# A change to a kernel

A Trainium2 kernel in Tile for eight cores. Each change is traced through the code before it is run; then its result is given, and at the end why.

## The inputs

From the reference program:

~~~python
kernel_name = 'mk_adaln_d1_jaxref_r4_e93ad5'
~~~

The reference program's inputs, by name, type and shape, before any split over the cores:

~~~text
L0_attn_x: bfloat16 [4, 1024, 256]
L0_attn_W_q: bfloat16 [256, 256]
L0_attn_b_q: bfloat16 [256]
L0_attn_W_k: bfloat16 [256, 256]
L0_attn_b_k: bfloat16 [256]
L0_attn_W_v: bfloat16 [256, 256]
L0_attn_b_v: bfloat16 [256]
L0_attn_W_o: bfloat16 [256, 256]
L0_attn_b_o: bfloat16 [256]
L0_ffn_in_proj_w: bfloat16 [768, 256]
L0_ffn_in_proj_b: bfloat16 [768]
L0_ffn_out_proj_w: bfloat16 [256, 256]
L0_ffn_out_proj_b: bfloat16 [256]
L0_ffn_ln1_g: bfloat16 [256]
L0_ffn_ln1_b: bfloat16 [256]
L0_ffn_ln2_g: bfloat16 [256]
L0_ffn_ln2_b: bfloat16 [256]
L0_ffn_wg: bfloat16 [256, 8]
L0_ffn_w1: bfloat16 [8, 256, 1024]
L0_ffn_b1: bfloat16 [8, 1024]
L0_ffn_w2: bfloat16 [8, 1024, 256]
L0_ffn_b2: bfloat16 [8, 256]
L0_c: bfloat16 [4, 256]
L0_wmod: bfloat16 [256, 1536]
~~~

## The kernel

This version passes the check below. Parts that the changes do not touch are left out, as marked.

~~~python
import numpy as np
from concourse import mybir
import concourse.bass as bass
F16 = mybir.dt.float16
BF = mybir.dt.bfloat16
F32 = mybir.dt.float32
ALU = mybir.AluOpType
ACTF = mybir.ActivationFunctionType
AX = mybir.AxisListType
LN2 = float(np.log(2.0))
def input_shard_spec():
    ab = ("core_a", "core_b")
    e8 = ("core_a", "core_b", "hbm")
    return {
        "L0_attn_x": (ab, None, None),
        "L0_attn_W_q": ("hbm", None),
        "L0_attn_W_k": ("hbm", None),
        "L0_attn_W_v": ("hbm", None),
        "L0_attn_b_q": ("hbm",),
        "L0_attn_b_v": ("hbm",),
        "L0_attn_W_o": (None, "hbm"),
        "L0_ffn_out_proj_w": (e8, None),
# ... lines 23 to 29 left out
def _tables():
    r = np.arange(128)
    i = r % 16
    th = 1.0 / 10000.0 ** ((i % 8) / 8.0)
# ... lines 34 to 36 left out
    rope = np.stack([cos, sin], 1).astype(np.float16)
    import ml_dtypes
    bf = ml_dtypes.bfloat16
    I = np.eye(128, dtype=np.float32)
    PA = np.zeros((128, 128), np.float32)
    PB = np.zeros((128, 128), np.float32)
# ... lines 43 to 77 left out
    rev = np.tile((8 - np.arange(8))[None, :], (128, 1)).astype(np.float32)
# ... lines 79 to 91 left out
def kernel(tc, ins, outs):
    nc = tc.nc
    out = outs[0]
    A = lambda n: ins["L0_attn_" + n]
    F = lambda n: ins["L0_ffn_" + n]
# ... lines 97 to 100 left out
    with es:
        sb = es.enter_context(tc.sbuf_pool(name="sb", bufs=1))
# ... lines 103 to 105 left out
        T = lambda shape, dt, name, tag=None: sb.tile(shape, dt, name=name, tag=tag or name)
        cnt = [0]
        BUFS = {"s": 2, "o": 1, "b0": 1, "b1": 1, "b2": 1}
        def PS(shape, dt=F32, tag="x"):
            cnt[0] += 1
            return ps.tile(shape, dt, name="ps%d" % cnt[0], tag=tag, bufs=BUFS[tag])
        LAT = 0.2
        te = {"PE": 0.0, "ACT": 0.0, "DVE": 0.0, "PL": 0.0}
        class Thread:
            def __init__(self, t=0.0, e=None):
                self.t, self.e = t, e
        th = [Thread()]
        def op(e, cost):
            x = th[0]
            s0 = max(te[e], x.t + (LAT if x.e != e else 0.0))
            te[e] = x.t = s0 + cost
            x.e = e
        def size(ap):
            n = 1
            for d in ap.shape[1:]:
                n *= d
            return n
        class Eng:
            def __init__(self, real, e):
                self.real, self.e = real, e
# ... lines 131 to 147 left out
        V, S, PL = Eng(nc.vector, "DVE"), Eng(nc.scalar, "ACT"), Eng(nc.gpsimd, "PL")
        memset_v, memset_p = nc.vector.memset, nc.gpsimd.memset
        area = [0.0]
        def mm(out, lhsT, rhs, **kw):
            n = size(rhs)
            tp = kw.get("tile_position")
            if tp is not None:
                n /= 2 if lhsT.shape[0] < 128 or lhsT.shape[1] == 64 else 4
            op("PE", max(n, 40) / 2300.0)
            area[0] += size(rhs) * lhsT.shape[0] * lhsT.shape[1] / 16384.0
            return nc.tensor.matmul(out, lhsT=lhsT, rhs=rhs, **kw)
        def tr(out, in_, ident):
            op("PE", 128 / 2300.0)
            area[0] += 128
            return nc.tensor.transpose(out, in_, ident)
        free = {"b0": 0.0, "b1": 0.0, "b2": 0.0}
        used = {}
        def bank(shape, dt=F32, hold=False):
            tag = min(free, key=lambda k: free[k])
            th[0].t = max(th[0].t, free.pop(tag))
            t = PS(shape, dt, tag)
            used[tag] = hold
            t_of[id(t)] = tag
            keepalive.append(t)
            return t
        t_of, keepalive = {}, []
        def release(t):
            tag = t_of[id(t)]
            used.pop(tag)
            free[tag] = th[0].t + LAT
        def release_step():
            for tag in [k for k, h in used.items() if not h]:
                used.pop(tag)
                free[tag] = th[0].t + LAT
        DBG = False
        warm = T([128, 512], BF, "warm")
        memset_v(warm[:], 0.0)
        S.preload_act_table_set("natural_log_exp_and_others")
        xt = T([128, 8, 256], BF, "xt")
        xv = A("x").rearrange("b (s p) d -> p (b s) d", p=128)
        dma = nc.sync.dma_start
        ccol = T([128, 2], BF, "ccol")
        bqk = T([128, 2], BF, "bqk")
        dma(out=ccol[:], in_=ins["L0_c"].rearrange("b (c p) -> p (b c)", p=128), allow_slow_non_contiguous=True)
        dma(out=xt[:, 0:2], in_=xv[:, 0:2])
        dma(out=xt[:, 2:4], in_=xv[:, 2:4])
        wmod = T([128, 2, 1536], BF, "wmod")
        wmv = ins["L0_wmod"].rearrange("(c p) o -> p c o", p=128)
        cbf = T([128, cbf_np.shape[1]], BF, "cbf")
        S.dma_start(out=cbf[:], in_=nc.inline_tensor(cbf_np, name="cbf_t")[:, :])
        S.dma_start(out=wmod[:, :, 0:512], in_=wmv[:, :, 0:512])
        wqkv = T([128, 3, 256], BF, "wqkv")
        for i, n in ((1, "W_k"), (0, "W_q"), (2, "W_v")):
            dma(out=wqkv[:, i], in_=A(n)[:, :])
        c16 = T([128, c16_np.shape[1]], F16, "c16")
        PL.dma_start(out=c16[:], in_=nc.inline_tensor(c16_np, name="c16_t")[:, :])
        PL.dma_start(out=bqk[:, 0:1], in_=A("b_q").rearrange("(c p) -> p c", p=128), allow_slow_non_contiguous=True)
        PL.dma_start(out=bqk[:, 1:2], in_=A("b_k").rearrange("(c p) -> p c", p=128), allow_slow_non_contiguous=True)
        c32 = T([128, 6], F32, "c32")
        PL.dma_start(out=c32[:], in_=nc.inline_tensor(c32_np, name="c32_t")[:, :])
        pid = PL.partition_id()
        rope = T([128, 2, 1024], F16, "rope")
        ropet = nc.inline_tensor(rope_np, name="rope_t")
        dma(out=rope[:, :, 0:512], in_=ropet[:, :, 0:512])
        dma(out=xt[:, 4:8], in_=xv[:, 4:8])
        dma(out=rope[:, :, 512:1024], in_=ropet[:, :, 512:1024])
        cbf2 = T([128, cbf2_np.shape[1]], BF, "cbf2")
        dma(out=cbf2[:], in_=nc.inline_tensor(cbf2_np, name="cbf2_t")[:, :])
        rowsB = T([32, 128], BF, "rowsB")
        rb = {}
        nrow = 0
        w1 = T([128, 2, 1024], BF, "w1")
        dma(out=w1[:], in_=F("w1").rearrange("e (c p) f -> p (e c) f", p=128))
        w2 = T([128, 8, 256], BF, "w2")
        dma(out=w2[:], in_=F("w2").rearrange("e (c p) d -> p (e c) d", p=128))
        for n, ap, k in (("eb1", F("b1"), 8), ("eb2", F("b2"), 2)):
            dma(out=rowsB[nrow:nrow + k], in_=ap.rearrange("o (c p) -> (o c) p", p=128))
            rb[n] = nrow
            nrow += k
        for n, ap, k in (("b_o", A("b_o"), 2), ("b_v", A("b_v"), 1), ("g1", F("ln1_g"), 2), ("b1n", F("ln1_b"), 2),
                         ("g2", F("ln2_g"), 2), ("b2n", F("ln2_b"), 2), ("opb", F("out_proj_b"), 2),
                         ("ipb", F("in_proj_b"), 6)):
            dma(out=rowsB[nrow:nrow + k], in_=ap.rearrange("(c p) -> c p", p=128))
            rb[n] = nrow
            nrow += k
        xsS = T([128, 8, 256], BF, "xsS")
        xsv = A("x")[0].rearrange("(g r q) d -> g q r d", g=4, r=8)
        for g in range(4):
            dma(out=xsS[32 * g:32 * g + 32], in_=xsv[g])
        dma(out=wmod[:, :, 512:1536], in_=wmv[:, :, 512:1536])
        wo = T([128, 2, 128], BF, "wo")
        dma(out=wo[:], in_=A("W_o").rearrange("(c p) d -> p c d", p=128))
        opl = T([32, 256], BF, "opl")
        dma(out=opl[:], in_=F("out_proj_w")[:, :])
        ipl = T([96, 256], BF, "ipl")
        PL.dma_start(out=ipl[0:64], in_=F("in_proj_w")[bass.ds(pid * 64, 64)])
        PL.dma_start(out=ipl[64:96], in_=F("in_proj_w")[bass.ds(pid * 32 + 512, 32)])
        isc = T([96, 1], F32, "isc")
        PL.dma_start(out=isc[:], in_=nc.inline_tensor(isc_np, name="isc_t")[bass.ds(pid, 1)].rearrange("o p -> p o"), allow_slow_non_contiguous=True)
        tabL = T([128, 2, 256], BF, "tabL")
        dma(out=tabL[:, 0], in_=F("ln1_g").rearrange("(a f) -> a f", a=1).to_broadcast([128, 256]))
        dma(out=tabL[:, 1], in_=F("ln1_b").rearrange("(a f) -> a f", a=1).to_broadcast([128, 256]))
        wg = T([128, 2, 8], BF, "wg")
        dma(out=wg[:], in_=F("wg").rearrange("(c p) e -> p c e", p=128))
        c16b = T([128, c16b_np.shape[1]], F16, "c16b")
# ... lines 253 to 255 left out
        PL.dma_start(out=ltm[:], in_=ltt[bass.ds(pid, 1)].rearrange("o p e -> p (o e)"))
        Ib = cbf[:, 0:128]
        PA, PB = cbf[:, 128:256], cbf[:, 256:384]
# ... lines 259 to 285 left out
        def wqkv_T(c):
            wp = PS([128, 5, 128], BF, "b%d" % c)
            for i, P_, k_ in ((1, PA, 2), (1, PB, 3), (0, PA, 0), (0, PB, 1), (2, Ib, 4)):
                tr(wp[:, k_], wqkv[:, i, c * 128:(c + 1) * 128], P_)
            S.copy(out=wT[:, c], in_=wp[:])
        def warmup(n):
            wps = PS([128, 512], tag="b2")
            for _ in range(n):
                mm(wps[:], lhsT=warm[:, 0:128], rhs=warm[:], start=True, stop=True)
        def rstd(mv, n, tag):
            r = wk.tile([128, n], F32, name="rstd_" + tag)
            S.activation(out=r[:], in_=mv[:, :, 1], func=ACTF.Ln, bias=epsb[:])
            S.activation(out=r[:], in_=r[:], func=ACTF.Exp, scale=-0.5)
            return r
        def neg_mr(mv, r, n, tag):
            nm = wk.tile([128, n], F32, name="nmr_" + tag)
            V.scalar_tensor_tensor(out=nm[:], in0=mv[:, :, 0], scalar=-1.0, in1=r[:], op0=ALU.mult, op1=ALU.mult)
            return nm
        QT = T([128, 1024], F16, "QT")
        KT = T([128, 1024], F16, "KT")
        KM = [T([128, 1024], F16, "KE"), T([128, 1024], F16, "KO")]
        QM = [T([128, 1024], F16, "QE"), T([128, 1024], F16, "QO")]
        hT = T([128, 2, 1024], F16, "hT")
        sqs = [T([128, 2, 512], BF, "sq0"), T([128, 2, 512], BF, "sq1")]
        abq = [[T([128, 2, 512], F16, "ab%d%d" % (c, k)) for k in range(2)] for c in range(2)]
# ... lines 311 to 313 left out
        def ln_stats(c):
            t0 = 4 * c
            st = wk.tile([128, 4, 6], F32, name="bst")
            mv = mvs[c]
            for i in range(4):
                V.bn_stats(out=st[:, i], in_=xt[:, t0 + i])
                if i:
                    V.bn_aggr(out=mv[:, i - 1], in_=st[:, i - 1])
            V.bn_aggr(out=mv[:, 3], in_=st[:, 3])
        def ln_apply(c, r, nm, eng):
            t0 = 4 * c
            for i in range(4):
                eng[i].tensor_scalar(out=xns[c][:, i], in0=xt[:, t0 + i], scalar1=r[:, i:i + 1], scalar2=nm[:, i:i + 1],
                                     op0=ALU.mult, op1=ALU.add)
        def h_trans(c, d, act, tag=None):
            tp = PS([128, 512], F16, tag) if tag else bank([128, 512], F16)
            for i in range(4):
                tr(tp[:, i * 128:(i + 1) * 128], xns[c][:, i, d * 128:(d + 1) * 128], I16)
            cs = slice(c * 512, (c + 1) * 512)
            if act:
                S.activation(out=hT[:, d, cs], in_=tp[:], func=ACTF.Identity, scale=ca1[:, d:d + 1], bias=modc[:, d:d + 1])
            else:
                V.tensor_scalar(out=hT[:, d, cs], in0=tp[:], scalar1=ca1[:, d:d + 1], scalar2=modc[:, d:d + 1], op0=ALU.mult, op1=ALU.add)
        def proj(c, qk, j, lo=0, hi=512, tag=None, act=False, sq=None, first=False):
            ab = abq[c][qk]
            cs = slice(c * 512 + lo, c * 512 + hi)
            pq = PS([128, 512], tag=tag) if tag else bank([128, 512])
            for d in range(2):
                mm(pq[:, lo:hi], lhsT=wT[:, d, 2 * qk + j], rhs=hT[:, d, cs], start=(d == 0), stop=(d == 1))
            bcol = bAB[:, 2 * qk + j:2 * qk + j + 1]
            if first:
                with Off("sqf"):
                    S.activation(out=sqs[c][:, qk, lo:hi], in_=pq[:, lo:hi], func=ACTF.Square, bias=bcol)
                sq = None
            if act:
                S.activation(out=ab[:, j, lo:hi], in_=pq[:, lo:hi], func=ACTF.Identity, bias=bcol)
            else:
                V.tensor_scalar(out=ab[:, j, lo:hi], in0=pq[:, lo:hi], scalar1=bcol, scalar2=None, op0=ALU.add)
            if sq == "act":
                S.activation(out=sqs[c][:, qk, lo:hi], in_=pq[:, lo:hi], func=ACTF.Square, bias=bcol)
            elif sq is not None:
                sq.tensor_tensor(out=sqs[c][:, qk, lo:hi], in0=ab[:, 0, lo:hi], in1=ab[:, 0, lo:hi], op=ALU.mult)
        def rot(c, qk, lo=0, hi=512):
            ab = abq[c][qk]
            cs = slice(c * 512 + lo, c * 512 + hi)
            V.tensor_tensor(out=ab[:, :, lo:hi], in0=ab[:, :, lo:hi], in1=rope[:, :, cs], op=ALU.mult)
            V.tensor_tensor(out=(KT if qk else QT)[:, cs], in0=ab[:, 0, lo:hi], in1=ab[:, 1, lo:hi], op=ALU.add)
        def knorms(c, tag=None):
            kp = PS([128, 512], tag=tag) if tag else bank([128, 512])
            mm(kp[:], lhsT=knorm, rhs=sqs[c][:, 1], start=True, stop=True)
            V.tensor_reduce(out=kmx[:, c:c + 1], in_=kp[:], axis=AX.X, op=ALU.max)
            V.tensor_scalar(out=kmc[c][:], in0=kmx[:, 0:1], scalar1=kmx[:, 1:2], scalar2=510.0, op0=ALU.max, op1=ALU.max)
        def kmask(c, e, act=False):
            cs = slice(c * 512, c * 512 + 512)
            if act:
                S.activation(out=KM[e][:, cs], in_=KT[:, cs], func=ACTF.Identity, scale=c32[:, e:e + 1], bias=c32[:, 2 + e:3 + e])
            else:
                V.tensor_scalar(out=KM[e][:, cs], in0=KT[:, cs], scalar1=c32[:, e:e + 1], scalar2=c32[:, 2 + e:3 + e],
                                op0=ALU.mult, op1=ALU.add)
        Us = [T([128, 512], F32, "U0"), T([128, 512], F32, "U1")]
        def qnorms(c, lo, hi=512, tag=None):
            qp_ = PS([128, 512], tag=tag) if tag else bank([128, 512])
            mm(qp_[:, lo:hi], lhsT=qnorm, rhs=sqs[c][:, 0, lo:hi], start=True, stop=True)
            U = Us[c]
            S.activation(out=U[:, lo:hi], in_=qp_[:, lo:hi], func=ACTF.Ln, bias=tiny[:], scale=kmc[c][:])
            S.activation(out=U[:, lo:hi], in_=U[:, lo:hi], func=ACTF.Exp, scale=0.5)
        def qshift(c, e, lo, hi=512):
            us = slice(c * 512 + lo, c * 512 + hi)
            V.scalar_tensor_tensor(out=QM[e][:, us], in0=Us[c][:, lo:hi], scalar=c32[:, 4 + e:5 + e], in1=QT[:, us],
                                   op0=ALU.mult, op1=ALU.add)
        def vproj(c, act, tag=None):
            t0 = 4 * c
            vp = PS([128, 4, 128], tag=tag) if tag else bank([128, 4, 128])
            for i in range(4):
                for d in range(2):
                    mm(vp[:, i], lhsT=hT[:, d, (t0 + i) * 128:(t0 + i + 1) * 128], rhs=wT[:, d, 4], start=(d == 0), stop=(d == 1))
            vv = vp[:].rearrange("p s (h i) -> p s h i", i=16)
            if act:
                S.copy(out=Vp[:, t0:t0 + 4, :, 0:16], in_=vv)
            else:
                V.tensor_copy(out=Vp[:, t0:t0 + 4, :, 0:16], in_=vv)
        def prep0():
# ... lines 396 to 409 left out
            for o in range(4):
                for c in range(2):
                    mm(mp[:, o:o + 1], lhsT=wmod[:, c, o * 128:(o + 1) * 128], rhs=silu[:, c:c + 1], start=(c == 0), stop=(c == 1))
            for i in range(2):
                for j, P_ in enumerate((PA, PB)):
# ... lines 415 to 421 left out
            h_trans(0, 1, True, "b1")
            ln_stats(1)
            proj(0, 1, 0, tag="b2", act=True, sq="act")
            r1n[0] = rstd(mvs[1], 4, "c")
            proj(0, 1, 1, tag="o")
            proj(0, 0, 0, 256, 512, tag="b0", act=True, sq="act")
            proj(0, 0, 1, 256, 512, tag="b1")
            nm1 = neg_mr(mvs[1], r1n[0], 4, "c")
            ln_apply(1, r1n[0], nm1, [PL, PL, PL, PL])
            rot(0, 1)
            knorms(0, tag="b2")
            kmask(0, 0, True)
            kmask(0, 1, False)
            qnorms(0, 256, tag="b0")
            rot(0, 0, 256, 512)
            qshift(0, 0, 256)
            qshift(0, 1, 256)
            vproj(0, True, tag="o")
            warmup(5)
        r1n = {}
        ev = {}
        class Off:
            def __init__(self, name):
                self.name = name
            def __enter__(self):
                self.old = th[0]
                th[0] = Thread(self.old.t, self.old.e)
            def __exit__(self, *a):
                ev[self.name] = th[0].t
                th[0] = self.old
        def dep(*names):
            th[0].t = max([th[0].t] + [ev[n] + LAT for n in names])
        def prep1():
            h_trans(1, 0, False)
            h_trans(1, 1, True)
            done.add("hT1")
            yield 1
            proj(1, 1, 0, sq="act", first=True)
            ev["sqk"] = th[0].t
            yield 1
            proj(1, 0, 0, 0, 256, sq="act", first=True)
            yield 1
            knorms(1)
            with Off("kmc"):
                pass
            yield 1
            proj(1, 0, 1, 0, 256)
            rot(1, 0, 0, 256)
            yield 1
            dep("kmc")
            qnorms(1, 0, 256)
            qshift(1, 0, 0, 256)
            qshift(1, 1, 0, 256)
            done.add("q1")
        def prep1q():
            proj(1, 0, 0, 256, 512, act=le(), sq="act")
            yield 1
            proj(1, 0, 1, 256, 512, act=le())
            rot(1, 0, 256, 512)
            yield 1
            qnorms(1, 256, 512)
            qshift(1, 0, 256)
            qshift(1, 1, 256)
            done.add("q2")
        def le():
            return te["ACT"] < te["DVE"]
        def prep1k():
            proj(1, 1, 1, act=le())
            yield 0
            rot(1, 1)
            kmask(1, 0, le())
            kmask(1, 1)
            yield 1
            vproj(1, le())
            done.add("k1")
        done = set()
        mpb = T([128, 8, 4], F32, "mpb")
        def exact_rows(tp):
            for ti in range(2):
                t = 2 * tp + ti
                md = mpad[:, ti].rearrange("p (j c) -> p j c", c=16)
                nb = (t + 2) // 2
                for j in range(4):
                    rs = slice(32 * j, 32 * j + 32)
                    for b in range(nb):
                        s0 = 256 * b
                        n = min(256, 128 * (t + 1) - s0)
                        sp = bank([128, 2, 256])
                        for k, e in enumerate((1, 0)):
                            mm(sp[:, k, 0:n], lhsT=QT[rs, t * 128:(t + 1) * 128], rhs=KM[e][rs, s0:s0 + n], start=(k == 0), stop=False,
                               tile_position=(32 * j, 0), skip_group_check=True)
                        if b == nb - 1:
                            mm(sp[:, :, n - 128:n], lhsT=Ib, rhs=m0m.unsqueeze(1).to_broadcast([128, 2, 128]), start=False, stop=True, skip_group_check=True)
                        dst = md[:, 2 * j:2 * j + 2, 0] if nb == 1 else mpb[:, 2 * j:2 * j + 2, b]
                        V.tensor_reduce(out=dst, in_=sp[:, :, 0:n], axis=AX.X, op=ALU.max, negate=True)
                        yield 1
                if nb > 1:
                    V.tensor_reduce(out=md[:, :, 0], in_=mpb[:, :, 0:nb], axis=AX.X, op=ALU.min)
            mt = bank([128, 2, 128], F16)
            for t in range(2):
                tr(mt[:, t], mpad[:, t], I16)
            us = slice(256 * tp, 256 * tp + 256)
            for e in range(2):
                V.scalar_tensor_tensor(out=QM[e][:, us], in0=mt[:].rearrange("p a b -> p (a b)"), scalar=c32[:, 2 + e:3 + e],
                                       in1=QT[:, us], op0=ALU.mult, op1=ALU.add)
        def prep_exact():
            proj(0, 0, 0, 0, 256)
            yield 1
            proj(0, 0, 1, 0, 256)
            rot(0, 0, 0, 256)
            yield 1
            yield from exact_rows(0)
            done.add("exact")
        xr = T([128, 8, 256], BF, "xr")
        msg = T([128, 512], F16, "msg")
        allM = T([128, 8, 512], F16, "allM")
        tabs = T([128, 6, 256], F16, "tabs")
        bBt, G2t, B2t, CBt, SBt, SBO = (tabs[:, k] for k in range(6))
        G1t, B1t = tabL[:, 0], tabL[:, 1]
        colB = T([128, 32], F32, "colB")
        colBh = T([128, 32], BF, "colBh")
        rowA = T([12, 8, 128], F16, "rowA")
        tabD = nc.dram_tensor("tabD", [4, 12, 128], F16)
# ... lines 545 to 549 left out
        def bc(col, n=128):
            return col.to_broadcast([128, n])
        def bcast(outs_, src, pattern, how, name=None):
            with tc.collective(replica_groups=G8, shared_outs=[outs_], sems=1) as cc:
                (r,) = cc.sems
                inc = cc.remote_dma_broadcast_einops(outs_, src, remote_sem=r, **{how: pattern})
                cc.wait_inc(r, inc, acquire=[outs_])
            if name:
                ev[name] = max(te["PL"], th[0].t) + 4.0
        def early_exchange():
            bcast(xr[:], xsS[:], "R p S c -> S p R c", "rearrange")
        def evac(out, in_):
            if te["ACT"] + (0.0 if phase[0] else 0.4) < te["DVE"]:
                S.copy(out=out, in_=in_)
            else:
                V.tensor_copy(out=out, in_=in_)
        phase = [0]
        def side_w():
            cp = bank([128, 32], BF)
            tr(cp[:, 0:nrow], rowsB[0:nrow], Ib[0:nrow, 0:nrow])
            V.tensor_copy(out=colB[:, 0:nrow], in_=cp[:, 0:nrow])
            V.tensor_copy(out=colBh[:, 0:nrow], in_=cp[:, 0:nrow])
            done.add("colB")
            yield 1
            w1T = T([128, 8, 256], BF, "w1T")
            for hf in range(2):
                tp = bank([128, 4, 256], BF)
                for f in range(4):
                    for d in range(2):
                        tr(tp[:, f, d * 128:(d + 1) * 128], w1[:, d, (hf * 4 + f) * 128:(hf * 4 + f + 1) * 128], Ib)
                evac(w1T[:, hf * 4:hf * 4 + 4], tp[:])
                yield 1
            for d in range(2):
                wp = bank([128, 256])
                for f in range(8):
                    mm(wp[:], lhsT=w1T[:, f, d * 128:(d + 1) * 128], rhs=w2[:, f], start=(f == 0), stop=(f == 7))
                evac(wsend[:, 256 * d:256 * d + 256], wp[:])
                yield 1
            bp = bank([128, 2])
            for d in range(2):
                for f in range(8):
                    mm(bp[:, d:d + 1], lhsT=w2[:, f, d * 128:(d + 1) * 128], rhs=colBh[:, rb["eb1"] + f:rb["eb1"] + f + 1],
                       start=(f == 0), stop=(f == 7))
            V.tensor_tensor(out=wsend[:, 512:514], in0=bp[:], in1=colB[:, rb["eb2"]:rb["eb2"] + 2], op=ALU.add)
            bcast(wall[:], wsend[:], "R p f -> S p R f", "repeat", "wall")
            yield 1
            dep("wall")
            yield 1
            bt = bank([8, 2, 128], F16)
            for c in range(2):
                tr(bt[:, c], wall[:, :, 512 + c], I16)
            V.tensor_copy(out=b12r[:], in_=bt[:].rearrange("p a b -> p (a b)"))
            done.add("wall")
        def side_m():
            mp = bank([128, 8])
            for o in range(8):
                for c in range(2):
                    mm(mp[:, o:o + 1], lhsT=wmod[:, c, (o + 4) * 128:(o + 5) * 128], rhs=silu[:, c:c + 1], start=(c == 0), stop=(c == 1))
            V.tensor_copy(out=modB[:], in_=mp[:])
            yield 0
            ga = T([128, 2, 2], F32, "ga")
            lo, ge = T([128, 2, 2], F32, "lo"), T([128, 2, 2], F32, "ge")
            src = modB[:].rearrange("p (a b) -> p a b", b=2)[:, 0::3]
            PL.tensor_scalar(out=lo[:], in0=src, scalar1=-0.25, scalar2=None, op0=ALU.min)
            PL.tensor_scalar(out=ga[:], in0=src, scalar1=0.25, scalar2=None, op0=ALU.max)
            PL.tensor_scalar(out=ge[:], in0=src, scalar1=0.0, scalar2=None, op0=ALU.is_ge)
            PL.tensor_tensor(out=ga[:], in0=ga[:], in1=lo[:], op=ALU.subtract)
            PL.tensor_tensor(out=ga[:], in0=ga[:], in1=ge[:], op=ALU.mult)
            PL.tensor_tensor(out=ga[:], in0=ga[:], in1=lo[:], op=ALU.add)
            wos = T([128, 2, 128], F16, "wos")
            for o in range(2):
                PL.tensor_scalar(out=wos[:, o], in0=wo[:, o], scalar1=ga[:, 0, o:o + 1], scalar2=None, op0=ALU.mult)
            ips, ops = T([96, 256], F16, "ips"), T([32, 256], F16, "ops")
            PL.tensor_scalar(out=ips[:], in0=ipl[:], scalar1=isc[:], scalar2=None, op0=ALU.mult)
            PL.tensor_copy(out=ops[:], in_=opl[:])
            R = T([128, 12], F16, "R")
            for k, (a_, n) in enumerate(((0, "b_o"), (1, "g2"), (1, "b2n"))):
                PL.tensor_tensor(out=R[:, 2 * k:2 * k + 2], in0=ga[:, a_], in1=colB[:, rb[n]:rb[n] + 2], op=ALU.mult)
            PL.tensor_scalar(out=R[:, 6:8], in0=modB[:, 4:6], scalar1=1.0, scalar2=None, op0=ALU.add)
            PL.tensor_copy(out=R[:, 8:10], in_=modB[:, 2:4])
            PL.tensor_tensor(out=R[:, 10:12], in0=modB[:, 2:4], in1=colB[:, rb["opb"]:rb["opb"] + 2], op=ALU.add)
            PL.tensor_scalar(out=bq2[:], in0=colB[:, rb["ipb"]:rb["ipb"] + 2], scalar1=0.125, scalar2=None, op0=ALU.mult)
            yield 1
            tp = bank([128, 512], F16)
            for d in range(2):
                tr(tp[:, 96 * d:96 * d + 96], ips[:, 128 * d:128 * d + 128], I16[0:96, 0:96])
                tr(tp[:, 192 + 32 * d:224 + 32 * d], ops[:, 128 * d:128 * d + 128], I16[0:32, 0:32])
                tr(tp[:, 256 + 128 * d:384 + 128 * d], wos[:, d], I16)
            evac(msg[:], tp[:])
            bcast(allM[:], msg[:], "R p f -> S p R f", "repeat", "msg")
            yield 1
            rp = bank([12, 128], F16)
            tr(rp[:], R[:], I16)
            rowS = T([12, 128], F16, "rowS")
            evac(rowS[:], rp[:])
            bcast(rowA[:], rowS[:], "R p f -> S p R f", "repeat", "rows")
            nc.sync.dma_start(out=tabD[:].rearrange("l k f -> k l f"), in_=rowA[:, 0::2])
            for l in range(4):
                nc.sync.dma_start(out=tabs[32 * l:32 * l + 32].rearrange("p k f -> p (k f)"),
                                  in_=tabD[l].rearrange("k f -> (k f)").rearrange("(a f) -> a f", a=1).to_broadcast([32, 1536]))
            ev["tabs"] = ev["rows"] + 4.0
            done.add("side")
        OT = T([128, 1024], F16, "OT")
        OA = [T([128, 8, 32], F16, "OA%d" % g) for g in range(4)]
        OD = {}
        class Pair:
            def __init__(self, t0, st):
                self.t0, self.st = t0, st
                t1 = t0 + 256
                self.w = t1 - max(t0, 128 * st)
                self.q0 = t1 - self.w
                diag = 128 * st >= t0
                self.pre, self.post = diag and t0 == 0, diag and t0 != 0
                self.first, self.last = st == 0, st == t1 // 128 - 1
                self.S, self.P = [None, None], [None, None]
            def scores(self, k):
                Sx = self.S[k] = PS([128, 2, 2, 256], tag="s")
                for e in range(2):
                    for j in (2 * k, 2 * k + 1):
                        rs = slice(32 * j, 32 * j + 32)
                        mm(Sx[:, j % 2, e, 0:self.w], lhsT=KM[e][rs, self.st * 128:(self.st + 1) * 128], rhs=QM[e][rs, self.q0:self.q0 + self.w],
                           start=(e == 0 or not self.pre), stop=not self.pre, tile_position=(32 * j, 0), skip_group_check=True)
                if self.pre:
                    for j in range(2):
                        mm(Sx[:, j, :, 0:128], lhsT=Ib, rhs=caus.unsqueeze(1).to_broadcast([128, 2, 128]), start=False, stop=True, skip_group_check=True)
            def exp(self, k):
                w = self.w
                P_ = self.P[k] = pp.tile([128, 2, 2, w], BF, name="P")
                S.activation(out=P_[:].rearrange("p a b c -> p (a b) c"), in_=self.S[k][:, :, :, 0:w].rearrange("p a b c -> p (a b) c"),
                             func=ACTF.Exp, scale=0.25)
                if self.post:
                    with Off("mask"):
                        pd = P_[:, :, :, 0:128].rearrange("p a b c -> p (a b) c")
                        V.tensor_tensor(out=pd, in0=pd, in1=tri01.unsqueeze(1).to_broadcast([128, 4, 128]), op=ALU.mult)
            def pv(self):
                if self.first:
                    OD[self.t0] = PS([128, 2, 256], F32, "o")
                od = OD[self.t0]
                for e in range(2):
                    for j in range(4):
                        mm(od[32 * j:32 * j + 32, e, 256 - self.w:256], lhsT=Vp[:, self.st, 2 * j + e],
                           rhs=self.P[j // 2][:, j % 2, e], start=(self.first and e == 0), stop=self.last,
                           tile_position=(0, 32 * j), skip_group_check=True)
        def norm(t0):
            g = t0 // 256
            tt = wk.tile([128, 2, 8, 32], F32, name="tt")
            rc = wk.tile([128, 2, 8], F32, name="rc")
            on = wk.tile([128, 8, 2, 16], F16, name="on")
            V.transpose(out=tt[:].rearrange("p a b c -> p (a b c)"), in_=OD[t0][:].rearrange("p a b -> p (a b)"))
            V.tensor_scalar(out=rc[:], in0=tt[:, :, :, 16], scalar1=1e-36, scalar2=None, op0=ALU.max)
            if t0:
                V.tensor_reduce(out=dmn[:, g:g + 1], in_=rc[:].rearrange("p a b -> p (a b)"), axis=AX.X, op=ALU.min)
            V.reciprocal(out=rc[:], in_=rc[:])
            for e in range(2):
                V.tensor_tensor(out=on[:, :, e], in0=tt[:, e, :, 0:16], in1=rc[:, e].unsqueeze(2).to_broadcast([128, 8, 16]), op=ALU.mult)
            V.transpose(out=OT[:, t0:t0 + 256], in_=on[:].rearrange("p a b c -> p (a b c)"))
            V.tensor_scalar(out=OT[:, t0:t0 + 256], in0=OT[:, t0:t0 + 256], scalar1=colB[:, rb["b_v"]:rb["b_v"] + 1], scalar2=None, op0=ALU.add)
            bcast(OA[g][:], OT[:, t0:t0 + 256].rearrange("p (s c) -> p s c", s=8), "R p S c -> S p R c", "rearrange", "OA%d" % g)
            done.add("OA%d" % g)
        class Fill:
            def __init__(self):
                self.q = []
            def add(self, gen, ok=None, need=1, t=0.0, low=False):
                self.q.append([gen, ok, need, Thread(t), low])
            def run(self, n):
                gen, ok, need, t, low = self.q[n]
                old = th[0]
                th[0] = t
                r = next(gen, "end")
                release_step()
                th[0] = old
                if r == "end":
                    self.q.pop(n)
                else:
                    self.q[n][2] = 1 if r is None else r
            def able(self, n):
                gen, ok, need, t, low = self.q[n]
                return need <= len(free) and (ok is None or ok())
            def wait(self, n):
                need, t = self.q[n][2:4]
                f = sorted(free.values())
                return max([t.t] + ([f[need - 1]] if need else [])) + LAT - te["PE"]
            def step(self, slack=0.15):
                for n in range(len(self.q)):
                    if self.able(n) and self.wait(n) <= slack and not (self.q[n][4] and te["DVE"] > te["PE"] + 0.6):
                        self.run(n)
                        return True
                return False
            def force(self):
                c = [(self.wait(n), n) for n in range(len(self.q)) if self.able(n)]
                assert c, [(x[0].__name__, x[2]) for x in self.q]
                w, n = c[0]
                t0 = te["PE"]
                while not phase[0] and te["PE"] < t0 + w - 0.3 and dummy(256):
                    pass
                self.run(n)
            def until(self, *labels):
                while not all(l in done for l in labels):
                    if not self.step():
                        self.force()
        def dummy(n):
            if not free:
                return False
            tag = min(free, key=lambda k: free[k])
            if free[tag] > te["PE"]:
                return False
            t = PS([128, 512], F32, tag)
            th[0] = Thread(te["PE"], "PE")
            mm(t[:, 0:n], lhsT=warm[:, 0:128], rhs=warm[:, 0:n], start=True, stop=True)
            free[tag] = te["PE"] + LAT
            return True
        def attention(chunks, fill, need):
            pairs = [Pair(t0, st) for t0 in chunks for st in range((t0 + 256) // 128)]
            tiles = [(i, k) for i in range(len(pairs)) for k in range(2)]
            ends = {-2: 0.0, -1: 0.0}
            def scores(n):
                i, k = tiles[n]
                if k == 0:
                    fill.until(*need.get((pairs[i].t0, pairs[i].st), ()))
                th[0] = Thread(ends[n - 2], "ACT")
                pairs[i].scores(k)
                return th[0].t
            a0 = area[0]
            def quota(n):
                return a0 + 1600 * ends[n]
            rdy = scores(0)
            pend = None
            for n, (i, k) in enumerate(tiles):
                p = pairs[i]
                th[0] = Thread(rdy, "PE")
                p.exp(k)
                ends[n] = th[0].t
                if pend is not None and k == 0:
                    th[0] = Thread(te["PE"] - 0.3, "PE")
                    norm(pend)
                    pend = None
                if n + 1 < len(tiles):
                    rdy = scores(n + 1)
                if k == 1 and i > 0:
                    th[0] = Thread(ends[n - 2], "ACT")
                    pairs[i - 1].pv()
                    if pairs[i - 1].last:
                        pend = pairs[i - 1].t0
                if DBG:
                    print("W", n, round(ends[n], 1), round(area[0] - a0 - 1600 * ends[n]), tiles[n], {k: round(v, 1) for k, v in te.items()}, [(x[0].__name__, round(x[3].t, 1)) for x in fill.q][:7])
                while te["PE"] < ends[n] - 0.1 and area[0] < quota(n) and (fill.step() or (te["PE"] < ends[n] - 0.3 and dummy(256))):
                    pass
            th[0] = Thread(ends[len(tiles) - 1], "ACT")
            pairs[-1].pv()
            norm(pairs[-1].t0)
        y1k = T([128, 4, 256], F16, "y1k")
        y1T = T([128, 4, 2, 128], F16, "y1T")
# ... lines 802 to 804 left out
        ohT = T([8, 4, 128], F16, "ohT")
        s2b = {}
        def s2t(g, name, shape, dt):
            if (g, name) not in s2b:
                s2b[g, name] = T(shape, dt, "%s_%d" % (name, g))
            return s2b[g, name]
        def stage2(g):
            t = lambda name, shape, dt: s2t(g, name, shape, dt)
            dep("OA%d" % g, "msg", "tabs")
            yield 1
            if "x1s" not in s2b:
                s2b["x1s"] = T([128, 4, 256], F32, "x1s", "w1T")
            x1s = s2b["x1s"]
            X = bank([128, 256], hold=True)
            mm(X[:], lhsT=I16, rhs=bBt, start=True, stop=False, skip_group_check=True)
            for k in range(3):
                for l in range(4):
                    mm(X[32 * l:32 * l + 32, :], lhsT=Ib[:, 32 * g:32 * g + 32] if k == 0 else OA[g][:, 2 * l + k - 1],
                       rhs=xr[:, 2 * l] if k == 0 else allM[:, 2 * l + k - 1, 256:512], start=False, stop=(k == 2), tile_position=(0, 32 * l), skip_group_check=True)
            st, mv = t("st", [128, 6], F32), t("mv", [128, 1, 2], F32)
            V.bn_stats(out=st[:], in_=X[:])
# ... lines 826 to 833 left out
            h2, hmO = t("h2", [128, 256], F16), t("hmO", [128, 256], F16)
            with Off("hmO%d" % g):
                PL.tensor_tensor(out=hmO[:], in0=hm[:], in1=SBO, op=ALU.add)
            V.tensor_tensor(out=h2[:], in0=hm[:], in1=SBt, op=ALU.add)
            with Off("x1s%d" % g):
                V.tensor_tensor(out=x1s[:, g], in0=X[:], in1=B2t, op=ALU.add)
            release(X)
            yield 1
# ... lines 842 to 894 left out
            PT = t("PT", [128, 2, 2, 128], F16)
# ... lines 896 to 905 left out
            Y = bank([128, 256], hold=True)
# ... lines 907 to 923 left out
                V.tensor_scalar(out=y1T[:, g, c], in0=tp[:, c], scalar1=colB[:, rb["g1"] + c:rb["g1"] + c + 1],
                                scalar2=colB[:, rb["b1n"] + c:rb["b1n"] + c + 1], op0=ALU.mult, op1=ALU.add)
# ... lines 926 to 942 left out
        ohd = nc.dram_tensor("ohd", [4, 1024], F16)
        def moe(g, k):
            t = lambda name, shape, dt: s2t(g, name, shape, dt)
            dlt, ex, gs = t("dlt", [128, 8], F32), t("ex", [128, 8], F32), t("gs", [128, 1], F32)
            th[0].t = te["DVE"]
            ot_ = bank([8, 128], F16)
            tr(ot_[:], oh[:, g], I16)
            V.tensor_copy(out=ohT[:, g], in_=ot_[:])
            yield 0
            with Off("gate%d" % g):
                S.activation(out=ex[:], in_=dlt[:], func=ACTF.Exp, accum_out=gs[:])
                V.reciprocal(out=gate[:, g:g + 1], in_=gs[:])
            if k is not None:
                nc.sync.dma_start(out=ohd[g].rearrange("(e t) -> e t", e=8), in_=ohT[:, g])
                nc.sync.dma_start(out=Gs[k][:].rearrange("p e t -> p (e t)"), in_=ohd[g].rearrange("(a f) -> a f", a=1).to_broadcast([128, 1024]))
                th[0].t += 5.0
                yield 0
            for hf in range(2):
                if k is not None:
                    G = Gs[k][:, 4 * hf:4 * hf + 4]
                else:
                    yield 1
                    G = bank([128, 4, 128])
                    for e in range(4):
                        mm(G[:, e], lhsT=bc(oh[:, g, 4 * hf + e:4 * hf + e + 1]), rhs=I16, start=True, stop=True)
                    G = G[:]
                V.tensor_tensor(out=ym[:, g, 4 * hf:4 * hf + 4], in0=y1T[:, g].unsqueeze(1).to_broadcast([128, 4, 2, 128]),
                                in1=G.unsqueeze(2).to_broadcast([128, 4, 2, 128]), op=ALU.mult)
                if k is not None:
                    yield 0
            done.add("ym%d" % g)
        ET = mybir.EngineType
# ... lines 975 to 981 left out
        def counts():
            V.tensor_reduce(out=dmm[:], in_=dmn[:], axis=AX.X, op=ALU.min)
            V.tensor_scalar(out=fl8[:], in0=dmm[:].to_broadcast([128, 8]), scalar1=3e-30, scalar2=None, op0=ALU.is_lt)
            cn = bank([32, 8])
            for g in range(4):
                mm(cn[:], lhsT=cind[:, g], rhs=oh[:, g], start=(g == 0), stop=False)
            mm(cn[:], lhsT=cind[:, 4], rhs=fl8[:], start=False, stop=True)
            V.tensor_copy(out=cntS[:], in_=cn[:])
            bcast(call[:], cntS[:], "R p f -> S p R f", "repeat", "call")
            release_step()
        def zmm(Z, order):
            for g in order:
                while "ym%d" % g not in done:
                    yield "wait"
                for e in range(8):
                    for c in range(2):
                        mm(Z[:, g], lhsT=ym[:, g, e, c], rhs=wall[:, e, c * 256:(c + 1) * 256], start=(e == 0 and c == 0), stop=False)
                    if e % 2:
                        yield 0
                mm(Z[:, g], lhsT=ohT[:, g], rhs=b12r[:], start=False, stop=True)
            done.add("Z")
        def keep(first):
            B = PS([128, 4, 8], tag="o")
# ... lines 1005 to 1022 left out
        ORD = (1, 2, 0, 3)
        def final(Z, kg):
# ... lines 1025 to 1027 left out
            def p1(g):
                st, mv = s2t(g, "st", [128, 6], F32), s2t(g, "mv", [128, 1, 2], F32)
                V.scalar_tensor_tensor(out=z[:, g], in0=Z[:, g], scalar=kg[:, g:g + 1], in1=y1k[:, g], op0=ALU.mult, op1=ALU.add)
                V.bn_stats(out=st[:], in_=z[:, g])
                V.bn_aggr(out=mv[:, 0], in_=st[:])
                r = s2t(g, "zr", [128, 1], F32)
                S.activation(out=r[:], in_=mv[:, :, 1], func=ACTF.Ln, bias=epsb[:])
                S.activation(out=r[:], in_=r[:], func=ACTF.Exp, scale=-0.5)
                zr[g] = (mv, r)
            def p2(g):
                mv, r = zr[g]
                nm = s2t(g, "znm", [128, 1], F32)
                V.scalar_tensor_tensor(out=nm[:], in0=mv[:, :, 0], scalar=-1.0, in1=r[:], op0=ALU.mult, op1=ALU.mult)
                S.activation(out=zn[:, g], in_=z[:, g], func=ACTF.Identity, scale=r[:], bias=nm[:])
            def p3(g):
                V.tensor_tensor(out=zn[:, g], in0=zn[:, g], in1=G2t, op=ALU.mult)
                V.tensor_tensor(out=res[:, g], in0=zn[:, g], in1=s2b["x1s"][:, g], op=ALU.add)
            p1(ORD[0])
            for i in range(4):
# ... lines 1047 to 1052 left out
        def gather():
            oo = T([128, 8, 4, 256], BF, "oo", "ym")
            ov = out.rearrange("b (g r q) f -> g b q r f", g=4, r=8)
            with tc.collective(replica_groups=G8, shared_outs=[oo[:]], sems=4) as cc:
                inc = {}
                for k, g in enumerate(ORD):
# ... lines 1059 to 1061 left out
            for k, g in enumerate(ORD):
                for l in range(4):
                    (nc.sync if l % 2 else nc.scalar).dma_start(out=ov[g, l], in_=oo[32 * l:32 * l + 32, :, g])
        with tc.manual_schedule(engines={ET.PE, ET.Activation, ET.DVE}):
            prep0()
            early_exchange()
            for k in te:
                te[k] = 0.0
            for k in free:
                free[k] = 0.0
            has = lambda *l: (lambda: all(x in done for x in l))
            fill = Fill()
            fill.add(prep1())
            fill.add(prep1k(), has("q1"))
            fill.add(prep_exact(), has("q1"))
            fill.add(prep1q(), has("k1"))
            fill.add(side_w(), has("q1"), t=3.0, low=True)
            fill.add(side_m(), has("colB"), t=6.0, low=True)
            for g in (1, 2, 0):
                fill.add(stage2(g), has("side", "OA%d" % g))
                fill.add(moe(g, {1: 0, 2: 1, 0: 0}[g]), has("oh%d" % g))
            attention((256, 512, 0, 768), fill, {(512, 0): ("q1",), (512, 4): ("k1",), (0, 0): ("exact",), (768, 0): ("q2",)})
            phase[0] = 1
            if DBG:
                print("SIM", te)
            fill.q.insert(0, [stage2(3), has("side"), 1, Thread(), False])
            Z = PS([128, 4, 256], tag="s")
            zg = zmm(Z, ORD)
            fill.add(moe(3, None), has("oh3"))
            zlive = [True]
            def zstep():
                if not zlive[0] or "wall" not in done:
                    return False
                n0 = cnt_mm[0]
                old = th[0]
                th[0] = Thread()
                r = next(zg, "end")
                th[0] = old
                if r == "end":
                    zlive[0] = False
                return r != "wait"
            cnt_mm = [0]
            def go(*labels):
                while not all(l in done for l in labels):
                    if not fill.step() and not zstep():
                        fill.force()
            go("oh0", "oh1", "oh2", "oh3")
            th[0] = Thread(te["DVE"], "DVE")
            counts()
            while fill.q:
# ... lines 1112 to 1120 left out
~~~

## The check

Each version is built for the chip and then run in the instruction-level simulator with its race detector on. The run must end, and the outputs must be finite and agree with the reference within bounds. A version can fail by a data race, a semaphore race, a deadlock, NaN or inf, wrong values, a read of memory that it has not written, or a refusal by the build. The simulator fills memory that was never written with NaN and refuses most reads of bytes that still belong to an earlier tile. Tile gives a tile its slot at its first write; tiles of one tag take their slots in the order in which the code first writes them, while other ready work may be reordered; a deadlock over slots is found when the kernel is built.

## Change 1, to the kernel above

~~~diff
--- before.py
+++ after.py
@@ -205,6 +205,8 @@
         PL.dma_start(out=bqk[:, 1:2], in_=A("b_k").rearrange("(c p) -> p c", p=128), allow_slow_non_contiguous=True)
         c32 = T([128, 6], F32, "c32")
         PL.dma_start(out=c32[:], in_=nc.inline_tensor(c32_np, name="c32_t")[:, :])
+        bvb, bvc = T([128, 1], BF, "bvb"), T([128, 1], F32, "bvc")
+        PL.dma_start(out=bvb[:], in_=A("b_v").rearrange("(c p) -> p c", p=128), allow_slow_non_contiguous=True)
         pid = PL.partition_id()
         rope = T([128, 2, 1024], F16, "rope")
         ropet = nc.inline_tensor(rope_np, name="rope_t")
@@ -224,7 +226,7 @@
             dma(out=rowsB[nrow:nrow + k], in_=ap.rearrange("o (c p) -> (o c) p", p=128))
             rb[n] = nrow
             nrow += k
-        for n, ap, k in (("b_o", A("b_o"), 2), ("b_v", A("b_v"), 1), ("g1", F("ln1_g"), 2), ("b1n", F("ln1_b"), 2),
+        for n, ap, k in (("b_o", A("b_o"), 2), ("g1", F("ln1_g"), 2), ("b1n", F("ln1_b"), 2),
                          ("g2", F("ln2_g"), 2), ("b2n", F("ln2_b"), 2), ("opb", F("out_proj_b"), 2),
                          ("ipb", F("in_proj_b"), 6)):
             dma(out=rowsB[nrow:nrow + k], in_=ap.rearrange("(c p) -> c p", p=128))
@@ -353,11 +355,15 @@
                 S.activation(out=sqs[c][:, qk, lo:hi], in_=pq[:, lo:hi], func=ACTF.Square, bias=bcol)
             elif sq is not None:
                 sq.tensor_tensor(out=sqs[c][:, qk, lo:hi], in0=ab[:, 0, lo:hi], in1=ab[:, 0, lo:hi], op=ALU.mult)
-        def rot(c, qk, lo=0, hi=512):
+        def rot(c, qk, lo=0, hi=512, eng=None):
+            eng = eng or V
             ab = abq[c][qk]
             cs = slice(c * 512 + lo, c * 512 + hi)
-            V.tensor_tensor(out=ab[:, :, lo:hi], in0=ab[:, :, lo:hi], in1=rope[:, :, cs], op=ALU.mult)
-            V.tensor_tensor(out=(KT if qk else QT)[:, cs], in0=ab[:, 0, lo:hi], in1=ab[:, 1, lo:hi], op=ALU.add)
+            eng.tensor_tensor(out=ab[:, :, lo:hi], in0=ab[:, :, lo:hi], in1=rope[:, :, cs], op=ALU.mult)
+            eng.tensor_tensor(out=(KT if qk else QT)[:, cs], in0=ab[:, 0, lo:hi], in1=ab[:, 1, lo:hi], op=ALU.add)
+        def rot_half(c, qk, j, eng):
+            cs = slice(c * 512, c * 512 + 512)
+            eng.tensor_tensor(out=abq[c][qk][:, j], in0=abq[c][qk][:, j], in1=rope[:, j, cs], op=ALU.mult)
         def knorms(c, tag=None):
             kp = PS([128, 512], tag=tag) if tag else bank([128, 512])
             mm(kp[:], lhsT=knorm, rhs=sqs[c][:, 1], start=True, stop=True)
@@ -428,6 +434,7 @@
             proj(0, 0, 1, 256, 512, tag="b1")
             nm1 = neg_mr(mvs[1], r1n[0], 4, "c")
             ln_apply(1, r1n[0], nm1, [PL, PL, PL, PL])
+            PL.tensor_copy(out=bvc[:], in_=bvb[:])
             rot(0, 1)
             knorms(0, tag="b2")
             kmask(0, 0, True)
@@ -457,7 +464,8 @@
             done.add("hT1")
             yield 1
             proj(1, 1, 0, sq="act", first=True)
-            ev["sqk"] = th[0].t
+            with Off("kj0"):
+                rot_half(1, 1, 0, PL)
             yield 1
             proj(1, 0, 0, 0, 256, sq="act", first=True)
             yield 1
@@ -477,7 +485,7 @@
             proj(1, 0, 0, 256, 512, act=le(), sq="act")
             yield 1
             proj(1, 0, 1, 256, 512, act=le())
-            rot(1, 0, 256, 512)
+            rot(1, 0, 256, 512, PL)
             yield 1
             qnorms(1, 256, 512)
             qshift(1, 0, 256)
@@ -488,7 +496,9 @@
         def prep1k():
             proj(1, 1, 1, act=le())
             yield 0
-            rot(1, 1)
+            rot_half(1, 1, 1, V)
+            dep("kj0")
+            V.tensor_tensor(out=KT[:, 512:1024], in0=abq[1][1][:, 0], in1=abq[1][1][:, 1], op=ALU.add)
             kmask(1, 0, le())
             kmask(1, 1)
             yield 1
@@ -525,10 +535,10 @@
                 V.scalar_tensor_tensor(out=QM[e][:, us], in0=mt[:].rearrange("p a b -> p (a b)"), scalar=c32[:, 2 + e:3 + e],
                                        in1=QT[:, us], op0=ALU.mult, op1=ALU.add)
         def prep_exact():
-            proj(0, 0, 0, 0, 256)
-            yield 1
-            proj(0, 0, 1, 0, 256)
-            rot(0, 0, 0, 256)
+            proj(0, 0, 0, 0, 256, act=le())
+            yield 1
+            proj(0, 0, 1, 0, 256, act=le())
+            rot(0, 0, 0, 256, PL)
             yield 1
             yield from exact_rows(0)
             done.add("exact")
@@ -564,13 +574,14 @@
             else:
                 V.tensor_copy(out=out, in_=in_)
         phase = [0]
-        def side_w():
+        def side_c():
             cp = bank([128, 32], BF)
             tr(cp[:, 0:nrow], rowsB[0:nrow], Ib[0:nrow, 0:nrow])
             V.tensor_copy(out=colB[:, 0:nrow], in_=cp[:, 0:nrow])
             V.tensor_copy(out=colBh[:, 0:nrow], in_=cp[:, 0:nrow])
             done.add("colB")
             yield 1
+        def side_w():
             w1T = T([128, 8, 256], BF, "w1T")
             for hf in range(2):
                 tp = bank([128, 4, 256], BF)
@@ -662,8 +673,10 @@
                 self.pre, self.post = diag and t0 == 0, diag and t0 != 0
                 self.first, self.last = st == 0, st == t1 // 128 - 1
                 self.S, self.P = [None, None], [None, None]
-            def scores(self, k):
+            def scores(self, k, extra=0):
                 Sx = self.S[k] = PS([128, 2, 2, 256], tag="s")
+                if extra >= 128:
+                    mm(Sx[:, 0].rearrange("p a b -> p (a b)")[:, 0:extra], lhsT=warm[:, 0:128], rhs=warm[:, 0:extra], start=True, stop=True, skip_group_check=True)
                 for e in range(2):
                     for j in (2 * k, 2 * k + 1):
                         rs = slice(32 * j, 32 * j + 32)
@@ -701,9 +714,9 @@
                 V.tensor_reduce(out=dmn[:, g:g + 1], in_=rc[:].rearrange("p a b -> p (a b)"), axis=AX.X, op=ALU.min)
             V.reciprocal(out=rc[:], in_=rc[:])
             for e in range(2):
-                V.tensor_tensor(out=on[:, :, e], in0=tt[:, e, :, 0:16], in1=rc[:, e].unsqueeze(2).to_broadcast([128, 8, 16]), op=ALU.mult)
+                PL.tensor_tensor(out=on[:, :, e], in0=tt[:, e, :, 0:16], in1=rc[:, e].unsqueeze(2).to_broadcast([128, 8, 16]), op=ALU.mult)
             V.transpose(out=OT[:, t0:t0 + 256], in_=on[:].rearrange("p a b c -> p (a b c)"))
-            V.tensor_scalar(out=OT[:, t0:t0 + 256], in0=OT[:, t0:t0 + 256], scalar1=colB[:, rb["b_v"]:rb["b_v"] + 1], scalar2=None, op0=ALU.add)
+            V.tensor_scalar(out=OT[:, t0:t0 + 256], in0=OT[:, t0:t0 + 256], scalar1=bvc[:], scalar2=None, op0=ALU.add)
             bcast(OA[g][:], OT[:, t0:t0 + 256].rearrange("p (s c) -> p s c", s=8), "R p S c -> S p R c", "rearrange", "OA%d" % g)
             done.add("OA%d" % g)
         class Fill:
@@ -731,7 +744,7 @@
                 return max([t.t] + ([f[need - 1]] if need else [])) + LAT - te["PE"]
             def step(self, slack=0.15):
                 for n in range(len(self.q)):
-                    if self.able(n) and self.wait(n) <= slack and not (self.q[n][4] and te["DVE"] > te["PE"] + 0.6):
+                    if self.able(n) and self.wait(n) <= slack and not (self.q[n][4] and te["DVE"] > te["PE"] + 0.4):
                         self.run(n)
                         return True
                 return False
@@ -762,12 +775,15 @@
             pairs = [Pair(t0, st) for t0 in chunks for st in range((t0 + 256) // 128)]
             tiles = [(i, k) for i in range(len(pairs)) for k in range(2)]
             ends = {-2: 0.0, -1: 0.0}
+            la = [area[0] - 600]
             def scores(n):
                 i, k = tiles[n]
                 if k == 0:
                     fill.until(*need.get((pairs[i].t0, pairs[i].st), ()))
                 th[0] = Thread(ends[n - 2], "ACT")
-                pairs[i].scores(k)
+                lack = 1050 - (area[0] - la[0])
+                pairs[i].scores(k, int(min(512, max(0, lack))) // 64 * 64)
+                la[0] = area[0]
                 return th[0].t
             a0 = area[0]
             def quota(n):
@@ -813,7 +829,7 @@
             dep("OA%d" % g, "msg", "tabs")
             yield 1
             if "x1s" not in s2b:
-                s2b["x1s"] = T([128, 4, 256], F32, "x1s", "w1T")
+                s2b["x1s"] = T([128, 4, 256], F32, "x1s", "wmod")
             x1s = s2b["x1s"]
             X = bank([128, 256], hold=True)
             mm(X[:], lhsT=I16, rhs=bBt, start=True, stop=False, skip_group_check=True)
@@ -1072,11 +1088,12 @@
             has = lambda *l: (lambda: all(x in done for x in l))
             fill = Fill()
             fill.add(prep1())
-            fill.add(prep1k(), has("q1"))
-            fill.add(prep_exact(), has("q1"))
+            fill.add(prep1k(), has("hT1"), low=True)
+            fill.add(side_c(), t=3.0, low=True)
+            fill.add(side_m(), has("colB"), t=5.0, low=True)
+            fill.add(prep_exact(), low=True)
             fill.add(prep1q(), has("k1"))
-            fill.add(side_w(), has("q1"), t=3.0, low=True)
-            fill.add(side_m(), has("colB"), t=6.0, low=True)
+            fill.add(side_w(), has("q1", "colB"), t=3.0, low=True)
             for g in (1, 2, 0):
                 fill.add(stage2(g), has("side", "OA%d" % g))
                 fill.add(moe(g, {1: 0, 2: 1, 0: 0}[g]), has("oh%d" % g))
~~~

### Trace

1. Hunks in order.
- New tiles `bvb` (bf16 [128,1]) and `bvc` (fp32 [128,1]), plus one gpsimd DMA from `b_v`.
- `b_v` leaves `rowsB`, so `nrow` and the `rb` offsets shift.
- `rot` takes an engine, and `rot_half` is new (`abq`, `rope`).
- `prep0` copies `bvb` to `bvc` on PL.
- `prep1` drops `ev["sqk"]` and adds `rot_half(1, 1, 0, PL)` under `Off("kj0")`.
- `prep1q` rotates on PL.
- `prep1k` splits its rotation and calls `dep("kj0")`.
- `prep_exact` may evict on ACT and rotates on PL.
- `side_w` is split into `side_c` and `side_w`.
- `scores` may issue an extra matmul into the first bank of tag "s".
- `norm` multiplies on PL and reads `bvc`.
- The low-priority threshold goes from 0.6 to 0.4.
- `attention` computes `lack`.
- `x1s` moves from tag "w1T" to tag "wmod".
- The fill list is reordered and regated.

2. `bvb`/`bvc`: who writes them before `scalar1=bvc[:]`? The DMA reads `A("b_v").rearrange("(c p) -> p c", p=128)`. The old row load had k=1 with p=128, so there are 128 values and the view is [128,1]. The old load was a plain sync DMA into bf16, so no cast arises here. `PL.tensor_copy(out=bvc[:], in_=bvb[:])` sits in `prep0`, which runs before `attention`, where `norm` is called. The value is the one that used to pass through the transpose. Closed.

3. Rows: 8+2 for the expert biases, then b_o 2, g1 2, b1n 2, g2 2, b2n 2, opb 2, ipb 6, which gives 28. It was 29. `rowsB` has 32 partitions, `cp` 32 columns and `colB` 32 columns. The 28 bf16 transpose columns are even, which suits the two-at-a-time word writes the Trainium skill describes on its PSUM page. Every other reader uses `rb[...]`, so the offsets follow. `rb["b_v"]` had one printed reader, in `norm`, and it is replaced.

4. PL operands. The rotations read and write `ab`, `rope`, `QT`, all fp16 SBUF. `norm` reads `tt` and `rc`, fp32 SBUF tiles, and writes `on`; the PSUM tile `OD` is still read by `V.transpose`. GpSimd therefore touches no PSUM, which the Trainium skill forbids. No operand crosses partitions between consecutive PL instructions. All these tiles are tracked, so DVE's `V.transpose(out=OT...)` waits for both PL writes of `on`.

5. Is an `ab` half multiplied before the square reads it? In `prep1`, `proj(1, 1, 0, sq="act", first=True)` squares `pq`, the PSUM bank, and then sets `sq = None`. The in-place product changes only `abq[1][1][:, 0]`. The norms never see a rotated value.

6. Key rotation: `prep1k` writes half 1 in `proj(1, 1, 1)`, multiplies it on V, then adds halves 0 and 1 into `KT[:, 512:1024]`. The product equals the old single `tensor_tensor` over both halves. It needs half 0 to be emitted first, and `dep("kj0")` raises a KeyError if `ev` lacks the name. `prep1k` is now gated only on `hT1`, set in `prep1`'s first step, while half 0 comes in the second. Can `prep1k` reach its second step first?

7. `fill.step` scans index 0 first, and `prep1` is index 0. `force` takes `c[0]`, the first able entry, and `prep1` with need 1 is able whenever a bank is free; no bank is held over a yield before `stage2`. So only `step` could overtake. After `prep1`'s first step its two banks are free at t1+0.2, so once `prep1k`'s first step has taken the third bank it is eligible when PE reaches about t1+0.25. `prep1k`'s first step must issue two 512-column matmuls (0.45) and an eviction, ending at tk; its second step has need 0 and is eligible at PE about tk+0.05. Overtaking needs tk < t1+0.2.

8. If the eviction goes to ACT, it queues behind `h_trans`'s ACT eviction, so tk exceeds t1 by a whole eviction. If it goes to DVE, it follows the DVE eviction of `h_trans(1, 0)` and 0.45 of PE time. The `low` guard also holds `prep1k` back while DVE leads PE by over 0.4. A long exp ahead on ACT could push t1 close to tk. The costs in `Eng.__getattr__` are left out, so the margin cannot be formed. The printed order favours `prep1`; a small risk remains.

9. `prep_exact` without the `q1` gate: it reads `hT` columns 0:256, `KM` columns 0:256, `knorm`-free projections and `I16`. `prep0` is mostly printed here: `kmask(0, 0, True)` and `kmask(0, 1, False)` write `KM[:, 0:512]`. `QT[:, 0:256]` is written by its own `rot`. `need` for (0, 0) still lists `exact`.

10. Extra matmul: `Sx[:, 0]` is [2,256] fp32, 2048 bytes, exactly one bank, and `extra` is at most 512. It has start=True and writes zeros from `warm`, which `memset_v` fills. The next write to that bank is e=0, j=2k with start=True, which clears the bits over all four quadrants and overwrites. With `pre`, e=1 has start=False, but its bits were just cleared, so it overwrites too. Does leftover data enter a sum? No: w is 256 when `pre`, and otherwise each write has start=True. Can it collide with a 32-row tile in the same bank? The extra uses all four row groups, so the 32-row tile after it needs rows the extra occupies; the Trainium skill has matmuls start and complete in program order.

11. `x1s` is 4*256*4 = 4096 bytes and `wmod` is 2*1536*2 = 6144, so it fits. Does any `wmod` reader come later than the first write of `x1s`? `prep0` reads columns 0:512 and `side_m` the rest in its first step. `stage2` is gated on `side`, set at the end of `side_m`, so all readers are emitted before `x1s` is first written. `w1T` now stands alone, so a late `side_w` cannot meet `x1s` in that slot.

12. `side_w` after `side_m`: the collective order changes identically on every core, since all run the same emission. `wall` readers in `zmm` are reached through `zstep`, which checks `"wall" not in done`. The drain loop is partly left out. PL's collective waits come before later PL products in program order, and each send depends only on earlier work, so no cycle appears.

13. `until` calls: `k1` is index 1, `exact` follows `side_c` and `side_m`, and `q2` follows `k1`. Each can be forced, because earlier entries finish or are not able. `colB` is set by `side_c` before its yield, so `side_m` has its gate.

14. Weighing: buffer ownership, bank clearing, slots and values all close. The riskiest new access is `dep("kj0")` and the read of `abq[1][1][:, 0]`; it is closed in the main by the scan order `for n in range(len(self.q))` with `prep1` first. The forecast is a pass, with leftover doubt about the emission model and the unseen drain loop.

Verdict before the run: it passes the check (chance of passing: 76 in 100).

### Result

The version passed the check.

## Why change 1 passed

A near version deadlocked:

~~~text
concourse.bass_interp.DeadlockException: Deadlock detected!
Tile x1s_902 (needed by I-947, InstTensorTensor from kernel.py::146) is waiting for a slot of tag 'w1T' of pool 'sb' (bufs=1); all of that tag's slots are held by w1T_831.
If the tiles on a line above must be live at the same time, raise bufs= for their tag or give some of them another tag.
Core 0, ins I-953, InstTensorScalarPtr from kernel.py::146 deadlocked waiting for instruction I-947, InstTensorTensor from kernel.py::146 to start in instruction I-953
Core 0, ins I-954, InstTensorScalarPtr from kernel.py::146 deadlocked waiting for instruction I-953, InstTensorScalarPtr from kernel.py::146 to start in instruction I-954
[cut]
~~~

From that version to this one:

~~~diff
--- before.py
+++ after.py
@@ -206,4 +206,6 @@
         c32 = T([128, 6], F32, "c32")
         PL.dma_start(out=c32[:], in_=nc.inline_tensor(c32_np, name="c32_t")[:, :])
+        bvb, bvc = T([128, 1], BF, "bvb"), T([128, 1], F32, "bvc")
+        PL.dma_start(out=bvb[:], in_=A("b_v").rearrange("(c p) -> p c", p=128), allow_slow_non_contiguous=True)
         pid = PL.partition_id()
         rope = T([128, 2, 1024], F16, "rope")
@@ -225,5 +227,5 @@
             rb[n] = nrow
             nrow += k
-        for n, ap, k in (("b_o", A("b_o"), 2), ("b_v", A("b_v"), 1), ("g1", F("ln1_g"), 2), ("b1n", F("ln1_b"), 2),
+        for n, ap, k in (("b_o", A("b_o"), 2), ("g1", F("ln1_g"), 2), ("b1n", F("ln1_b"), 2),
                          ("g2", F("ln2_g"), 2), ("b2n", F("ln2_b"), 2), ("opb", F("out_proj_b"), 2),
                          ("ipb", F("in_proj_b"), 6)):
@@ -433,4 +435,5 @@
             nm1 = neg_mr(mvs[1], r1n[0], 4, "c")
             ln_apply(1, r1n[0], nm1, [PL, PL, PL, PL])
+            PL.tensor_copy(out=bvc[:], in_=bvb[:])
             rot(0, 1)
             knorms(0, tag="b2")
@@ -714,5 +717,5 @@
                 PL.tensor_tensor(out=on[:, :, e], in0=tt[:, e, :, 0:16], in1=rc[:, e].unsqueeze(2).to_broadcast([128, 8, 16]), op=ALU.mult)
             V.transpose(out=OT[:, t0:t0 + 256], in_=on[:].rearrange("p a b c -> p (a b c)"))
-            V.tensor_scalar(out=OT[:, t0:t0 + 256], in0=OT[:, t0:t0 + 256], scalar1=colB[:, rb["b_v"]:rb["b_v"] + 1], scalar2=None, op0=ALU.add)
+            V.tensor_scalar(out=OT[:, t0:t0 + 256], in0=OT[:, t0:t0 + 256], scalar1=bvc[:], scalar2=None, op0=ALU.add)
             bcast(OA[g][:], OT[:, t0:t0 + 256].rearrange("p (s c) -> p s c", s=8), "R p S c -> S p R c", "rearrange", "OA%d" % g)
             done.add("OA%d" % g)
@@ -827,5 +830,5 @@
             yield 1
             if "x1s" not in s2b:
-                s2b["x1s"] = T([128, 4, 256], F32, "x1s", "w1T")
+                s2b["x1s"] = T([128, 4, 256], F32, "x1s", "wmod")
             x1s = s2b["x1s"]
             X = bank([128, 256], hold=True)
~~~

The place that could most easily have broken is the slot that `x1s` inherits. It now takes tag "wmod", whose last printed readers are the matmuls at the head of `side_m`: `lhsT=wmod[:, c, (o + 4) * 128:(o + 5) * 128]`. The first `stage2` to create it is gated by `has("side", "OA%d" % g)`, and `done.add("side")` ends `side_m`. So every printed `wmod` read is emitted before the first write of `x1s`, and the slot can be released.

The near version still had `s2b["x1s"] = T([128, 4, 256], F32, "x1s", "w1T")`. Its message says `x1s_902` waits for tag 'w1T', held by `w1T_831`. `w1T` is read inside `side_w`, between yields, and "side" does not imply that `side_w` is finished. `side_w` is queued low and after `side_m`, and the message shows `w1T_831` still holding the slot, so `stage2` emitted its `x1s` write while `w1T` readers were still to come. Under the manual schedule those PE and copy instructions stand behind work that waits for `x1s`, so the slot never frees; I-953 waits on I-947, and I-954 on I-953.

The rule, from the stated check and the message: with bufs=1 a tag's next tile waits until the earlier one's accesses are done. The `bvc` hunks also differ but do not touch that tag.

The trace in hindsight. The forecast was right. Step 11 decided it: 4096 against 6144 bytes, and `side` ordering the `wmod` readers before `x1s`; it also named the late `side_w`.

Step 9 is incomplete but not false: its list of what `prep_exact` reads leaves out `wT`, `bAB`, `rope`, `Ib`, `m0m`, `mpad` and `c32`.

Step 10 is false where it says "w is 256 when `pre`". For `t0` = 0 and `st` = 1, `pre` holds and `self.w` is 128. Its conclusion stands, because the e=0 write clears the whole bank's bits and `exp` reads only columns `0:w`.

Step 12 is false where it says that PL's collective waits come before later PL products. `cc.wait_inc` is called here without `block_collective=True`, so it only declares a coming count and itself holds no engine; later accesses of the `acquire=[outs_]` buffer wait for it. Pool is also not among the engines of `tc.manual_schedule`.

Step 7 says "no bank is held over a yield before `stage2`"; the printed fills bear this out.

The pass settles the `dep("kj0")` KeyError left open in steps 6 to 8, which rested on the unprinted costs, and the drain loop doubt of step 12. Whether step 10's back-to-back row tiling is safe on a chip: not run.

To carry over. When a tile is given another tile's tag with bufs=1 and the generators that use the two are requeued, check that the gate of the new tile's first write implies the last read of the old tile has been emitted.
